# Rescheduling of the attention tile loop (value-matrix setup, weighting, denominators) and retuning of the median search's start and work split

A Trainium2 kernel in raw Bass, reviewed for correctness before it was run.

## The reference

~~~python
import numpy as np
import jax
import jax.numpy as jnp
def _softmax(x, axis=-1):
    return jax.nn.softmax(x, axis=axis)
def _gelu(x):
    return jax.nn.gelu(x, approximate=True)
def _silu(x):
    return jax.nn.silu(x)
def _sigmoid(x):
    return jax.nn.sigmoid(x)
def _layernorm(x, axis=-1, eps=1e-5):
    m = jnp.mean(x, axis=axis, keepdims=True)
    v = jnp.var(x, axis=axis, keepdims=True)
    return (x - m) / jnp.sqrt(v + eps)
def _scatter_add(tgt, idx, src, axis=0):
    return tgt.at[idx].add(src)
def _segment_sum(src, seg, n):
    return jax.ops.segment_sum(src, seg, n)
kernel_name = 'mk_conv_seq_d2_conv_nchw64_d1e6c0'
def setup_inputs(seed: int = 0):
    np.random.seed(seed)
    _w = jnp.asarray
    def _rec_inputs():
        import jax
        import jax.numpy as jnp
        _gk = jax.random.key(seed)
        x = 0.000266 + 1 * jax.random.normal(jax.random.fold_in(_gk, 1), (16, 64, 128, 128), jnp.float32)
        return x
    x = _rec_inputs()
    def _L0_conv_setup():
        import jax, jax.numpy as jnp
        import numpy as np
        L = 1
        U = 2
        Q = 0.5
        NUMTAPS = 7
        KAISER_BETA = 6.0
        def make_kaiser_filter(fc, numtaps, beta=KAISER_BETA):
            m = np.arange(numtaps) - (numtaps - 1) / 2.0
            h = 2.0 * fc * np.sinc(2.0 * fc * m) * np.kaiser(numtaps, beta)
            h = h / h.sum()
            return h.astype(np.float32)
        def upfirdn2d(x, f, up=1, down=1, padding=0, gain=1.0):
            B, C, H, W = x.shape
            if up > 1:
                x = x.reshape(B, C, H, 1, W, 1)
                x = jnp.pad(x, ((0, 0), (0, 0), (0, 0), (0, up - 1), (0, 0), (0, up - 1)))
                x = x.reshape(B, C, H * up, W * up)
            p = int(padding)
            if p > 0:
                x = jnp.pad(x, ((0, 0), (0, 0), (p, p), (p, p)))
            fk = (f * jnp.asarray(gain, x.dtype) ** 0.5)[::-1].astype(x.dtype)
            k = fk.shape[0]
            Hc, Wc = (x.shape[2], x.shape[3])
            xf = x.reshape(B * C, 1, Hc, Wc)
            xf = jax.lax.conv_general_dilated(xf, fk.reshape(1, 1, 1, k), (1, 1), 'VALID')
            xf = jax.lax.conv_general_dilated(xf, fk.reshape(1, 1, k, 1), (1, 1), 'VALID')
            x = xf.reshape(B, C, xf.shape[2], xf.shape[3])
            if down > 1:
                x = x[:, :, ::down, ::down]
            return x
        key = jax.random.key(seed)
        x = jax.random.normal(key, (16, 64, 128, 128), dtype=jnp.float32)
        fc = 1.0 / (2.0 * L * U)
        lpf = jnp.asarray(make_kaiser_filter(fc, NUMTAPS))
        return {'x': x, 'lpf': lpf}
    _L0_conv_all = _L0_conv_setup()
    _L0_conv_in = {k: v for k, v in _L0_conv_all.items() if k in ('lpf', )}
    del _L0_conv_all
    def _L1_conv_setup():
        import jax, jax.numpy as jnp
        import numpy as np
        from jax import lax
        B, C, H, W = (4, 64, 128, 128)
        NUM_HEADS = 4
        D = C // NUM_HEADS
        SR1, SR2 = (8, 16)
        RED = 4
        EPS = 1e-05
        def _layernorm(x, gamma, beta):
            mu = jnp.mean(x, axis=-1, keepdims=True)
            var = jnp.var(x, axis=-1, keepdims=True)
            return (x - mu) * lax.rsqrt(var + EPS) * gamma + beta
        def _conv(x, w, stride, pad='VALID', groups=1):
            return lax.conv_general_dilated(x, w, (stride, stride), pad, dimension_numbers=('NCHW', 'OIHW', 'NCHW'), feature_group_count=groups)
        def _forward(x, fg_w1, fg_w2, q_w, q_b, sr1_w, sr1_b, ln1_g, ln1_b, kv1_w, kv1_b, sr2_w, sr2_b, ln2_g, ln2_b, kv2_w, kv2_b, dw_w, proj_w, proj_b):
            b, c, h, w = x.shape
            n = h * w
            spec = jnp.fft.rfft2(x, norm='ortho')
            mag = jnp.abs(spec)
            hid = jax.nn.gelu(jnp.einsum('bchw,oc->bohw', mag, fg_w1), approximate=False)
            gate = jax.nn.sigmoid(jnp.einsum('bchw,oc->bohw', hid, fg_w2))
            x_gated = jnp.fft.irfft2(spec * gate, s=(h, w), norm='ortho')
            xf = x + x_gated
            x_flat = xf.reshape(b, c, n).transpose(0, 2, 1)
            q = (x_flat @ q_w + q_b).reshape(b, n, NUM_HEADS, D).transpose(0, 2, 1, 3)
            def kv_path(sr_w, sr_b, ln_g, ln_b, kv_w, kv_b, stride):
                xs = _conv(xf, sr_w, stride) + sr_b[None, :, None, None]
                _, _, hs, ws = xs.shape
                xs_flat = _layernorm(xs.reshape(b, c, hs * ws).transpose(0, 2, 1), ln_g, ln_b)
                kv = xs_flat @ kv_w + kv_b
                k, v = (kv[..., :c], kv[..., c:])
                v_sp = v.transpose(0, 2, 1).reshape(b, c, hs, ws)
                v_sp = _conv(v_sp, dw_w, 1, pad=((1, 1), (1, 1)), groups=c)
                v = v_sp.reshape(b, c, hs * ws).transpose(0, 2, 1)
                return (k, v)
            k1, v1 = kv_path(sr1_w, sr1_b, ln1_g, ln1_b, kv1_w, kv1_b, SR1)
            k2, v2 = kv_path(sr2_w, sr2_b, ln2_g, ln2_b, kv2_w, kv2_b, SR2)
            k = jnp.concatenate([k1, k2], axis=1)
            v = jnp.concatenate([v1, v2], axis=1)
            nk = k.shape[1]
            k = k.reshape(b, nk, NUM_HEADS, D).transpose(0, 2, 1, 3)
            v = v.reshape(b, nk, NUM_HEADS, D).transpose(0, 2, 1, 3)
            scale = D ** (-0.5)
            attn = jax.nn.softmax(jnp.einsum('bhqd,bhkd->bhqk', q, k) * scale, axis=-1)
            out = jnp.einsum('bhqk,bhkd->bhqd', attn, v)
            out = out.transpose(0, 2, 1, 3).reshape(b, n, c)
            out = out @ proj_w + proj_b
            return out.transpose(0, 2, 1).reshape(b, c, h, w) + x
        key = jax.random.key(seed)
        ks = jax.random.split(key, 20)
        g = lambda i, shape, s=0.02: jax.random.normal(ks[i], shape, dtype=jnp.float32) * s
        inp = {'x': jax.random.normal(ks[0], (B, C, H, W), dtype=jnp.float32), 'fg_w1': g(1, (C // RED, C)), 'fg_w2': g(2, (C, C // RED)), 'q_w': g(3, (C, C)), 'q_b': g(4, (C,)), 'sr1_w': g(5, (C, C, SR1, SR1)), 'sr1_b': g(6, (C,)), 'ln1_g': 1.0 + g(7, (C,), 0.1), 'ln1_b': g(8, (C,), 0.1), 'kv1_w': g(9, (C, 2 * C)), 'kv1_b': g(10, (2 * C,)), 'sr2_w': g(11, (C, C, SR2, SR2)), 'sr2_b': g(12, (C,)), 'ln2_g': 1.0 + g(13, (C,), 0.1), 'ln2_b': g(14, (C,), 0.1), 'kv2_w': g(15, (C, 2 * C)), 'kv2_b': g(16, (2 * C,)), 'dw_w': g(17, (C, 1, 3, 3)), 'proj_w': g(18, (C, C)), 'proj_b': g(19, (C,))}
        return inp
    _L1_conv_all = _L1_conv_setup()
    _L1_conv_in = {k: v for k, v in _L1_conv_all.items() if k in ('fg_w1', 'fg_w2', 'q_w', 'q_b', 'sr1_w', 'sr1_b', 'ln1_g', 'ln1_b', 'kv1_w', 'kv1_b', 'sr2_w', 'sr2_b', 'ln2_g', 'ln2_b', 'kv2_w', 'kv2_b', 'dw_w', 'proj_w', 'proj_b', )}
    del _L1_conv_all
    return {
        "x": x,
        "L0_conv_lpf": _L0_conv_in["lpf"],
        "L1_conv_fg_w1": _L1_conv_in["fg_w1"],
        "L1_conv_fg_w2": _L1_conv_in["fg_w2"],
        "L1_conv_q_w": _L1_conv_in["q_w"],
        "L1_conv_q_b": _L1_conv_in["q_b"],
        "L1_conv_sr1_w": _L1_conv_in["sr1_w"],
        "L1_conv_sr1_b": _L1_conv_in["sr1_b"],
        "L1_conv_ln1_g": _L1_conv_in["ln1_g"],
        "L1_conv_ln1_b": _L1_conv_in["ln1_b"],
        "L1_conv_kv1_w": _L1_conv_in["kv1_w"],
        "L1_conv_kv1_b": _L1_conv_in["kv1_b"],
        "L1_conv_sr2_w": _L1_conv_in["sr2_w"],
        "L1_conv_sr2_b": _L1_conv_in["sr2_b"],
        "L1_conv_ln2_g": _L1_conv_in["ln2_g"],
        "L1_conv_ln2_b": _L1_conv_in["ln2_b"],
        "L1_conv_kv2_w": _L1_conv_in["kv2_w"],
        "L1_conv_kv2_b": _L1_conv_in["kv2_b"],
        "L1_conv_dw_w": _L1_conv_in["dw_w"],
        "L1_conv_proj_w": _L1_conv_in["proj_w"],
        "L1_conv_proj_b": _L1_conv_in["proj_b"],
    }
def reference(x, L0_conv_lpf, L1_conv_fg_w1, L1_conv_fg_w2, L1_conv_q_w, L1_conv_q_b, L1_conv_sr1_w, L1_conv_sr1_b, L1_conv_ln1_g, L1_conv_ln1_b, L1_conv_kv1_w, L1_conv_kv1_b, L1_conv_sr2_w, L1_conv_sr2_b, L1_conv_ln2_g, L1_conv_ln2_b, L1_conv_kv2_w, L1_conv_kv2_b, L1_conv_dw_w, L1_conv_proj_w, L1_conv_proj_b):
    import jax
    import jax.numpy as jnp
    def _L0_conv_ref(x, lpf):
        import jax, jax.numpy as jnp
        import numpy as np
        L = 1
        U = 2
        Q = 0.5
        NUMTAPS = 7
        KAISER_BETA = 6.0
        def make_kaiser_filter(fc, numtaps, beta=KAISER_BETA):
            m = np.arange(numtaps) - (numtaps - 1) / 2.0
            h = 2.0 * fc * np.sinc(2.0 * fc * m) * np.kaiser(numtaps, beta)
            h = h / h.sum()
            return h.astype(np.float32)
        def upfirdn2d(x, f, up=1, down=1, padding=0, gain=1.0):
            B, C, H, W = x.shape
            if up > 1:
                x = x.reshape(B, C, H, 1, W, 1)
                x = jnp.pad(x, ((0, 0), (0, 0), (0, 0), (0, up - 1), (0, 0), (0, up - 1)))
                x = x.reshape(B, C, H * up, W * up)
            p = int(padding)
            if p > 0:
                x = jnp.pad(x, ((0, 0), (0, 0), (p, p), (p, p)))
            fk = (f * jnp.asarray(gain, x.dtype) ** 0.5)[::-1].astype(x.dtype)
            k = fk.shape[0]
            Hc, Wc = (x.shape[2], x.shape[3])
            xf = x.reshape(B * C, 1, Hc, Wc)
            xf = jax.lax.conv_general_dilated(xf, fk.reshape(1, 1, 1, k), (1, 1), 'VALID')
            xf = jax.lax.conv_general_dilated(xf, fk.reshape(1, 1, k, 1), (1, 1), 'VALID')
            x = xf.reshape(B, C, xf.shape[2], xf.shape[3])
            if down > 1:
                x = x[:, :, ::down, ::down]
            return x
        B, C, H, W = x.shape
        q_in = jnp.quantile(x.reshape(B, C, -1), Q, axis=-1)
        x = x + jax.nn.relu(-q_in)[:, :, None, None]
        padding = lpf.shape[0] - 1
        y = upfirdn2d(x, lpf, up=U, padding=padding, gain=float(U) ** 2)
        y = jnp.maximum(y, 0.0)
        y = upfirdn2d(y, lpf, down=U, padding=0, gain=1.0)
        return y
    def _L1_conv_ref(x, fg_w1, fg_w2, q_w, q_b, sr1_w, sr1_b, ln1_g, ln1_b, kv1_w, kv1_b, sr2_w, sr2_b, ln2_g, ln2_b, kv2_w, kv2_b, dw_w, proj_w, proj_b):
        import jax, jax.numpy as jnp
        import numpy as np
        from jax import lax
        B, C, H, W = (4, 64, 128, 128)
        NUM_HEADS = 4
        D = C // NUM_HEADS
        SR1, SR2 = (8, 16)
        RED = 4
        EPS = 1e-05
        def _layernorm(x, gamma, beta):
            mu = jnp.mean(x, axis=-1, keepdims=True)
            var = jnp.var(x, axis=-1, keepdims=True)
            return (x - mu) * lax.rsqrt(var + EPS) * gamma + beta
        def _conv(x, w, stride, pad='VALID', groups=1):
            return lax.conv_general_dilated(x, w, (stride, stride), pad, dimension_numbers=('NCHW', 'OIHW', 'NCHW'), feature_group_count=groups)
        def _forward(x, fg_w1, fg_w2, q_w, q_b, sr1_w, sr1_b, ln1_g, ln1_b, kv1_w, kv1_b, sr2_w, sr2_b, ln2_g, ln2_b, kv2_w, kv2_b, dw_w, proj_w, proj_b):
            b, c, h, w = x.shape
            n = h * w
            spec = jnp.fft.rfft2(x, norm='ortho')
            mag = jnp.abs(spec)
            hid = jax.nn.gelu(jnp.einsum('bchw,oc->bohw', mag, fg_w1), approximate=False)
            gate = jax.nn.sigmoid(jnp.einsum('bchw,oc->bohw', hid, fg_w2))
            x_gated = jnp.fft.irfft2(spec * gate, s=(h, w), norm='ortho')
            xf = x + x_gated
            x_flat = xf.reshape(b, c, n).transpose(0, 2, 1)
            q = (x_flat @ q_w + q_b).reshape(b, n, NUM_HEADS, D).transpose(0, 2, 1, 3)
            def kv_path(sr_w, sr_b, ln_g, ln_b, kv_w, kv_b, stride):
                xs = _conv(xf, sr_w, stride) + sr_b[None, :, None, None]
                _, _, hs, ws = xs.shape
                xs_flat = _layernorm(xs.reshape(b, c, hs * ws).transpose(0, 2, 1), ln_g, ln_b)
                kv = xs_flat @ kv_w + kv_b
                k, v = (kv[..., :c], kv[..., c:])
                v_sp = v.transpose(0, 2, 1).reshape(b, c, hs, ws)
                v_sp = _conv(v_sp, dw_w, 1, pad=((1, 1), (1, 1)), groups=c)
                v = v_sp.reshape(b, c, hs * ws).transpose(0, 2, 1)
                return (k, v)
            k1, v1 = kv_path(sr1_w, sr1_b, ln1_g, ln1_b, kv1_w, kv1_b, SR1)
            k2, v2 = kv_path(sr2_w, sr2_b, ln2_g, ln2_b, kv2_w, kv2_b, SR2)
            k = jnp.concatenate([k1, k2], axis=1)
            v = jnp.concatenate([v1, v2], axis=1)
            nk = k.shape[1]
            k = k.reshape(b, nk, NUM_HEADS, D).transpose(0, 2, 1, 3)
            v = v.reshape(b, nk, NUM_HEADS, D).transpose(0, 2, 1, 3)
            scale = D ** (-0.5)
            attn = jax.nn.softmax(jnp.einsum('bhqd,bhkd->bhqk', q, k) * scale, axis=-1)
            out = jnp.einsum('bhqk,bhkd->bhqd', attn, v)
            out = out.transpose(0, 2, 1, 3).reshape(b, n, c)
            out = out @ proj_w + proj_b
            return out.transpose(0, 2, 1).reshape(b, c, h, w) + x
        return _forward(x, fg_w1, fg_w2, q_w, q_b, sr1_w, sr1_b, ln1_g, ln1_b, kv1_w, kv1_b, sr2_w, sr2_b, ln2_g, ln2_b, kv2_w, kv2_b, dw_w, proj_w, proj_b)
    def _gn(v, G=32, eps=1e-5):
        B_, C_, H_, W_ = v.shape
        g = v.reshape(B_, G, C_ // G, H_, W_)
        m = jnp.mean(g, axis=(2, 3, 4), keepdims=True)
        s = jnp.var(g, axis=(2, 3, 4), keepdims=True)
        return ((g - m) / jnp.sqrt(s + eps)).reshape(v.shape)
    def _ln_c(v, eps=1e-6):
        m = jnp.mean(v, axis=1, keepdims=True)
        s = jnp.var(v, axis=1, keepdims=True)
        return (v - m) / jnp.sqrt(s + eps)
    def _ln_t(v, eps=1e-5):
        m = jnp.mean(v, axis=-1, keepdims=True)
        s = jnp.var(v, axis=-1, keepdims=True)
        return (v - m) / jnp.sqrt(s + eps)
    def _to_tokens(v):
        B_, C_, H_, W_ = v.shape
        return v.reshape(B_, C_, H_ * W_).transpose(0, 2, 1)
    def _from_tokens(t, like):
        B_, C_, H_, W_ = like.shape
        return t.transpose(0, 2, 1).reshape(B_, C_, H_, W_)
    x = _L0_conv_ref(x, L0_conv_lpf)
    x = _L1_conv_ref(x, L1_conv_fg_w1, L1_conv_fg_w2, L1_conv_q_w, L1_conv_q_b, L1_conv_sr1_w, L1_conv_sr1_b, L1_conv_ln1_g, L1_conv_ln1_b, L1_conv_kv1_w, L1_conv_kv1_b, L1_conv_sr2_w, L1_conv_sr2_b, L1_conv_ln2_g, L1_conv_ln2_b, L1_conv_kv2_w, L1_conv_kv2_b, L1_conv_dw_w, L1_conv_proj_w, L1_conv_proj_b)
    return x
_drawn_inputs = setup_inputs
def setup_inputs(seed=0):
    import zlib
    import numpy as np
    out = dict(_drawn_inputs(seed))
    spreads = {}
    factors = {'L1_conv_fg_w1': 8.0,
     'L1_conv_fg_w2': 8.0,
     'L1_conv_q_w': 8.0,
     'L1_conv_q_b': 8.0,
     'L1_conv_sr1_w': 8.0,
     'L1_conv_sr1_b': 8.0,
     'L1_conv_ln1_g': 8.0,
     'L1_conv_ln1_b': 8.0,
     'L1_conv_kv1_w': 8.0,
     'L1_conv_kv1_b': 8.0,
     'L1_conv_sr2_w': 8.0,
     'L1_conv_sr2_b': 35.538,
     'L1_conv_ln2_g': 8.0,
     'L1_conv_ln2_b': 8.0,
     'L1_conv_kv2_w': 8.0,
     'L1_conv_kv2_b': 24.511,
     'L1_conv_dw_w': 8.0,
     'L1_conv_proj_w': 8.0,
     'L1_conv_proj_b': 8.0}
    for name, (base, spread) in spreads.items():
        noise = np.random.default_rng([zlib.crc32(name.encode()), seed]).standard_normal(out[name].shape)
        drawn = base * np.exp(spread * noise) if base else spread * noise
        out[name] = jnp.asarray(drawn.astype(out[name].dtype))
    for name, factor in factors.items():
        out[name] = (out[name] * factor).astype(out[name].dtype)
    return out
~~~

## The kernel before

This version passed the check below.

Parts that the change does not touch are left out, as marked.

~~~python
from contextlib import ExitStack
import numpy as np
import concourse.bass as bass
from concourse import mybir
F32 = mybir.dt.float32
BF16 = mybir.dt.bfloat16
ALU = mybir.AluOpType
ACT = mybir.ActivationFunctionType
AX = mybir.AxisListType
B, C, S = 16, 64, 128
NPIX = S * S
HALF = NPIX // 2
RANK = NPIX // 2
KH = 65
CK = 87
STEPS = 26
WAITS = 4
ORDER = [*range(33, 65), *range(33), *range(65, 128)]
AHEAD = 2
NP = 4
CUTS = [HALF * i // NP for i in range(NP + 1)]
MIDS = [a + int(0.44 * (b - a)) for a, b in zip(CUTS, CUTS[1:])]
SIGNED = sum(b - m for m, b in zip(MIDS, CUTS[1:]))
REMW = np.array([61, 62, 63, 64, 65, 66, 125, 126, 127])
REMY = np.array([128, 129, 130, 131, 132, 256, 257, 258, 259, 260])
BIG = 1.0e30
SMALL = {}
_off = 0
for _n, _w in (("ident", 128), ("pair", 128), ("ones64", 64), ("cdft", 128), ("sdft", 128), ("nsdft", 128),
               ("fdft", 128), ("edft", 128), ("swap", 128), ("phalf", 128),
               ("ut", 261), ("dt", 384), ("d0", 64), ("d1", 64), ("ur", 80), ("w1", 32), ("w2", 128), ("qw", 128), ("qb", 1),
               ("sr1b", 1), ("sr2b", 1), ("ln1g", 1), ("ln1b", 1), ("ln2g", 1), ("ln2b", 1),
               ("kv1w", 128), ("kv2w", 128), ("k1b", 1), ("v1b", 1), ("k2b", 1), ("v2b", 1),
               ("dw", 9), ("pw", 128)):
    SMALL[_n] = (_off, _w)
    _off += _w
NSMALL = _off
class Queue:
    def __init__(self, sem):
        self.sem, self.count, self.ops, self.seen = sem, 0, [], {}
    def wait(self, *tokens):
        for t in tokens:
            if t is not None and self.seen.get(t[0], 0) < t[1]:
                self.seen[t[0]] = t[1]
                self.ops.append(lambda e, t=t: e.wait_ge(t[0], t[1]))
    def do(self, fn, *tokens, inc=True):
        self.wait(*tokens)
        if not inc:
            self.ops.append(fn)
            return None
        self.count += 1
        self.ops.append(lambda e: fn(e).then_inc(self.sem, 1))
        return (self.sem, self.count)
    def dma(self, sem, n, out, in_, *tokens):
        self.wait(*tokens)
        self.ops.append(lambda e: e.dma_start(out, in_).then_inc(sem, 16))
        return (sem, 16 * n)
    def run(self, e):
        for op in self.ops:
            op(e)
def program(nc, xa, xb, lev, msel, xh, small, sr1w, sr2w, restw, out, nb=B):
    ctx = ExitStack()
    with ctx:
        def sb(name, shape, dt=F32):
            return ctx.enter_context(nc.sbuf_tensor(name, shape, dt))
        def sem(name):
            return ctx.enter_context(nc.semaphore(name))
# ... lines 68 to 72 left out
        Z = sb("Z", [128, C, S])
        R4 = sb("R4", [128, 8448])
        W = sb("Wk", [128, 3072])
# ... lines 76 to 80 left out
        KST = sb("KST", [104, 4, 320], BF16)
        identb = sb("identb", [128, 128], BF16)
        ps = ctx.enter_context(nc.psum_tensor("ps", [128, 8, 512], F32))
# ... lines 84 to 91 left out
        XH = [(R4, R2)[k // 4][:, o:o + 1024].rearrange("p (c w) -> p c w", c=8)
              for k, o in enumerate([0, 1024, 2048, 3072, 4352, 5376, 6400, 7424])]
        RE = R1[:, 0:C * KH].rearrange("p (c k) -> p c k", c=C)
        IM = R1[:, C * KH:2 * C * KH].rearrange("p (c k) -> p c k", c=C)
        MAG = R4[:, 0:66 * C].rearrange("p (k c) -> p k c", c=C)
        GATE = R4[:, 66 * C:132 * C].rearrange("p (k c) -> p k c", c=C)
        MAGT = R2[:, 0:33 * 128]
        HID = R2[0:32, 33 * 128:66 * 128]
        XF = R2[:, 0:S * C].rearrange("p (w c) -> p w c", c=C)
        XFT = R4[:, 0:64 * S].rearrange("p (v h) -> p v h", h=S)
        PB = R1[:, :].rearrange("p (b k n) -> p b k n", b=2, k=10)
        T1 = [W[:, 261 * i:261 * i + 261] for i in range(2)]
        Y = [W[:, 522 + 522 * i:1044 + 522 * i].rearrange("p (j n) -> p j n", j=2) for i in range(2)]
        VT = [W[:, 1566 + 261 * i:1827 + 261 * i] for i in range(2)]
        YR = [W[0:80, 2088 + 261 * i:2349 + 261 * i] for i in range(2)]
        T1R = W[0:72, 2610:2871]
        dr = R4[0:80, 7296:8320].rearrange("p (k n) -> p k n", k=8)
        XR = [W[:, 2872 + 72 * i:2944 + 72 * i].rearrange("p (g w) -> p g w", g=8) for i in range(2)]
        V = [R4[0:CK, 4224 + 1536 * i:5760 + 1536 * i].rearrange("p (i g n) -> p i g n", i=3, g=4) for i in range(2)]
        S1 = [W[:, 512 * i:512 * i + 512].rearrange("p (g k) -> p g k", g=4) for i in range(2)]
        SQR = [W[:, 1024 + 260 * i:1284 + 260 * i].rearrange("p (g k) -> p g k", g=4) for i in range(2)]
        SQI = [W[:, 1544 + 260 * i:1804 + 260 * i].rearrange("p (g k) -> p g k", g=4) for i in range(2)]
        A1 = [W[:, 512 * i:512 * i + 512].rearrange("p (g k) -> p g k", g=4) for i in range(2)]
        A2 = [W[:, 1024 + 512 * i:1536 + 512 * i].rearrange("p (g k) -> p g k", g=4) for i in range(2)]
        RR = [W[:, 2048 + 512 * i:2560 + 512 * i] for i in range(2)]
        XS, XQ, XN, KK = (R2[0:64, 320 * i:320 * i + 320] for i in range(4))
        VS = R2[0:64, 1280:1664]
        KS = R2[0:64, 1664:2144].bitcast(BF16).rearrange("p (l k) -> p l k", l=3)
        VX = R2[:, 2944:3328].rearrange("p (b k) -> p b k", b=12)
        XP = R2[:, 2944:3264]
        VP1 = R2[0:64, 2144:2468].rearrange("p (a b) -> p a b", a=18)
        VP2 = R2[0:64, 2468:2568].rearrange("p (a b) -> p a b", a=10)
        QL = R2[:, 3328:4352].bitcast(BF16)
        TAP1 = R1[:, 0:2048].rearrange("p (t o) -> p t o", o=64)
        TAP2 = R1[:, 2048:10240].rearrange("p (t o) -> p t o", o=64)
        QH = R5[:, 0:1024].bitcast(BF16)
        QM = R5[:, 1024:2048].bitcast(BF16)
        QS = [R6[0:104, 4096 * i:4096 * i + 4096].bitcast(BF16)
              .rearrange("p (h n) -> p h n", h=4) for i in range(2)]
        QS.append(R2[0:104, 4352:8448].bitcast(BF16).rearrange("p (h n) -> p h n", h=4))
        MX = [R2[:, 2576 + 16 * i:2592 + 16 * i].rearrange("p (a b) -> p a b", a=4) for i in range(2)]
        M8 = [R2[:, 2608 + 16 * i:2624 + 16 * i].bitcast(BF16).rearrange("p (a b c) -> p a b c", a=4, c=2)
              for i in range(2)]
        RD = [R2[:, 2640 + 16 * i:2656 + 16 * i].rearrange("p (a b) -> p a b", a=4) for i in range(2)]
        RX = [R2[:, 512 * i:512 * i + 512] for i in range(2)]
        MR = [W[0:8, 2560 + 256 * i:2816 + 256 * i].bitcast(BF16) for i in range(2)]
        OR = [W[:, 512 * i:512 * i + 512] for i in range(2)]
        ON = W[:, 1024:1536]
        RS = [W[:, 1536 + 512 * i:2048 + 512 * i] for i in range(2)]
# ... lines 141 to 163 left out
        def median(pe, act, dve, pool, t_xc, bank, bk, after):
# ... lines 165 to 185 left out
            for k in range(STEPS):
                mid = mids[:, k % 2:k % 2 + 1]
                b = dve.do(lambda e, k=k, mid=mid: e.tensor_tensor(mid, lo, hs[:, k + 1:k + 2], ALU.add), a, a2, up)
                for i in range(NP):
                    o0, o1, o2 = CUTS[i], MIDS[i], CUTS[i + 1]
                    a = dve.do(lambda e, i=i, o0=o0, o1=o1, mid=mid: e.tensor_scalar(
                        junk[:, 0:o1 - o0], xc[:, o0:o1], mid, None, ALU.is_le, ALU.add, accum_out=cnt[:, i:i + 1]),
                        b, *t_xc, after, free, a)
                    s_ = act.do(lambda e, i=i, o1=o1, o2=o2, mid=mid: e.activation(
                        junka[:, 0:o2 - o1], xc[:, o1:o2], ACT.Sign, bias=mid, scale=-1.0,
                        accum_out=cnt[:, NP + i:NP + i + 1]), b, *t_xc, after, free, s_)
                    if i == 0 and up is not None:
                        up = dve.do(lambda e: e.tensor_tensor(hi, hi, lift, ALU.min), up)
                    yield
                pe.do(lambda e: e.matmul(P0(NP), lhsT=c("pair"), rhs=cnt[:, 0:NP], start=True, stop=False),
                      a, s_, bk[0], inc=False)
                free = p = pe.do(lambda e: e.matmul(P0(NP), lhsT=c("phalf"), rhs=cnt[:, NP:2 * NP], start=False, stop=True))
                a = bk[0] = dve.do(lambda e: e.tensor_reduce(g, P0(NP), axis=AX.X, op=ALU.add), p)
# ... lines 204 to 225 left out
            a = dve.do(lambda e: e.tensor_reduce(pm[:, 0:1], mm, axis=AX.X, op=ALU.min), a)
            sw = pe.do(lambda e: e.transpose(ps[0:1, bank, 384:512], pm[:, 0:1], c("ident")), a, bk[0])
            a = bk[0] = dve.do(lambda e: e.tensor_copy(row[:, :], ps[0:1, bank, 384:512]), sw)
            a = dve.do(lambda e: e.tensor_tensor(row[:, 0:64], row[:, 0:64], row[:, 64:128], ALU.min), a)
# ... lines 230 to 237 left out
            a = dve.do(lambda e: e.tensor_scalar(q, q, -1.0, 0.0, ALU.mult, ALU.max), a)
            a = dve.do(lambda e: e.tensor_scalar(dg, c("ident", 64)[:, 0:64], q, None, ALU.mult), a)
            yield
            p = pe.do(lambda e: e.matmul(ps[:, bank, 448:512], lhsT=ones[:, :], rhs=dg, start=True, stop=True), a, bk[0])
# ... lines 242 to 244 left out
        def loop(it):
# ... lines 246 to 248 left out
            BA, BC, BT = [0], [3, 4], [5]
# ... lines 250 to 273 left out
            for n in range(C + 6):
                open_[0] = n >= WAITS
                if n % 8 == 0 and n < C:
                    rest_in(n // 8)
                if n < C:
# ... lines 279 to 284 left out
                if 0 <= m < C:
                    k, vb, x = m % 2, (m // 4) % 2, m % len(BT)
                    for i in range(3):
                        p = pe.do(lambda e, i=i, k=k, x=x: e.transpose(ps[0:CK, BT[x], 128 * i:128 * i + 128],
                                                                       VT[k][:, CK * i:CK * i + CK], c("ident")),
                                  tC[m], fT[x], inc=i == 2)
                    freeVT[k] = p
                    tV[m] = fT[x] = dve.do(lambda e, m=m, vb=vb, x=x: e.tensor_copy(
                        V[vb][:, :, m % 4, :], ps[0:CK, BT[x], 0:384].rearrange("p (i n) -> p i n", i=3)), p, freeV[vb])
                m = n - 1
                if 0 <= m < C:
# ... lines 296 to 298 left out
                    for j in range(2):
                        p = pe.do(lambda e, j=j, k=k: e.matmul(ps[:, 1 + j, 0:261], lhsT=ut[:, 128 * j:128 * j + 128],
                                                               rhs=T1[k], start=True, stop=True), tA[m], fB, inc=j == 1)
                    freeT[k] = p
                    tB[m] = fB = act.do(lambda e, k=k: e.activation(Y[k], ps[:, 1:3, 0:261], ACT.Relu, scale=4.0),
# ... lines 304 to 307 left out
                m = n - 5
                if 0 <= m < C and m % 4 == 3:
                    gq, vb = m // 4, (m // 4) % 2
                    for i in range(3):
                        p = pe.do(lambda e, i=i, vb=vb: e.matmul(ps[:, 6, :], lhsT=dt[:, i, :], rhs=V[vb][:, i, :, :],
                                                                 start=i == 0, stop=i == 2), tV[m], fD, inc=i == 2)
                    freeV[vb] = p
                    tZ[gq] = fD = dve.do(lambda e, gq=gq: e.tensor_copy(
                        Z[:, 4 * gq:4 * gq + 4, :], ps[:, 6, :].rearrange("p (g w) -> p g w", g=4)), p, (s_out, 16))
                m = n - 2
                if 0 <= m < C:
                    k, r, x = m % 2, m // 8, m % len(BC)
                    for j in range(2):
                        o = slice(64 * j, 64 * j + 64)
                        pe.do(lambda e, k=k, j=j, o=o, x=x: e.matmul(ps[o, BC[x], 0:261], lhsT=c(f"d{j}"), rhs=Y[k][:, j, :],
                                                                start=True, stop=False), tB[m], tR[r], fC[x], inc=False)
                    for j in range(2):
                        o = slice(64 * j, 64 * j + 64)
                        p = pe.do(lambda e, k=k, m=m, r=r, o=o, x=x: e.matmul(ps[o, BC[x], 0:261], lhsT=dr[:, m % 8, o], rhs=YR[r % 2],
                                                                         start=False, stop=True), inc=j == 1)
                    freeY[k] = p
                    if m % 8 == 7:
                        freeYR[r % 2] = p
                    tC[m] = fC[x] = dve.do(lambda e, k=k, x=x: e.tensor_copy(VT[k], ps[:, BC[x], 0:261]), p, freeVT[k])
                slot(1 if n % 3 else 0)
            last_of = {1: fB, 2: fB, 6: fD, **dict(zip(BA, fA)), **dict(zip(BC, fC)), **dict(zip(BT, fT))}
            f1, fr, fi = ([last_of[b], last_of[b + 1]] for b in (0, 2, 4))
            lD = last_of[6]
# ... lines 336 to 338 left out
            for n in range(17):
                slot(1)
                if n < 16:
                    k = n % 2
                    for i in range(4):
                        p = pe.do(lambda e, n=n, i=i, k=k: e.matmul(
                            ps[:, k, 128 * i:128 * i + 128], lhsT=Z[:, 4 * n + i, :], rhs=c("fdft"),
                            start=True, stop=True), tZ[n], f1[k], inc=i == 3)
                    tS[n] = f1[k] = dve.do(lambda e, k=k: e.tensor_copy(
                        S1[k], ps[:, k, :].rearrange("p (g k) -> p g k", g=4)), p, freeS[k], freeT[0], freeT[1], freeY[0], freeY[1], freeVT[0], freeVT[1])
                m = n - 1
                if m >= 0:
# ... lines 351 to 353 left out
                    pe.do(lambda e, k=k, pr=pr: e.matmul(pr, lhsT=c("cdft"), rhs=S1[k][:, :, 0:65],
                                                         start=True, stop=False), tS[m], fr[k], fi[k], inc=False)
                    p1 = pe.do(lambda e, k=k, pr=pr: e.matmul(pr[:, :, 1:64], lhsT=c("sdft"), rhs=S1[k][:, :, 65:128],
                                                              start=False, stop=True))
                    pe.do(lambda e, k=k, pi=pi: e.matmul(pi, lhsT=c("nsdft"), rhs=S1[k][:, :, 0:65],
                                                         start=True, stop=False), inc=False)
                    p2 = pe.do(lambda e, k=k, pi=pi: e.matmul(pi[:, :, 1:64], lhsT=c("cdft"), rhs=S1[k][:, :, 65:128],
                                                              start=False, stop=True))
# ... lines 362 to 375 left out
            for grp in range(9):
                k = grp % 2
                np_ = 4 if grp < 8 else 1
                for i in range(np_):
                    p = pe.do(lambda e, grp=grp, i=i, k=k: e.transpose(
                        ps[:, 5 + k, 128 * i:128 * i + 128],
                        MAG[:, 2 * (4 * grp + i):2 * (4 * grp + i) + 2, :].rearrange("p k c -> p (k c)"),
                        c("ident")), tq, mz, bk[k], inc=i == np_ - 1)
                bk[k] = dve.do(lambda e, grp=grp, np_=np_, k=k: e.tensor_copy(
                    MAGT[:, 512 * grp:512 * grp + 128 * np_], ps[:, 5 + k, 0:128 * np_]), p, freeT[0], freeT[1], tX[7])
                tT.append(bk[k])
            lT = bk
            bk = [f1[0], f1[1]]
            tH = []
            for grp in range(9):
# ... lines 391 to 394 left out
                bk[k] = act.do(lambda e, grp=grp, k=k, w=w: e.activation(HID[:, 512 * grp:512 * grp + w],
                                                                         ps[0:32, k, 0:w], ACT.Gelu), p)
                tH.append(bk[k])
                slot(1)
            lH = bk
            bk = [fr[0], fr[1]]
            tG = None
            for grp in range(9):
                k, np_ = grp % 2, 4 if grp < 8 else 1
                for i in range(np_):
                    pp = 4 * grp + i
                    p = pe.do(lambda e, pp=pp, i=i, k=k: e.matmul(
                        ps[:, 2 + k, 128 * i:128 * i + 128], lhsT=HID[:, 128 * pp:128 * pp + 128], rhs=c("w2", 32),
                        start=True, stop=True), tH[grp], bk[k], inc=i == np_ - 1)
                tG = bk[k] = act.do(lambda e, grp=grp, np_=np_, k=k: e.activation(
                    GATE[:, 8 * grp:8 * grp + 2 * np_, :].rearrange("p k c -> p (k c)"),
# ... lines 411 to 418 left out
            for n in range(18):
# ... lines 420 to 434 left out
                if 0 <= m < 16:
                    k = m % 2
                    for i in range(4):
                        o = ps[:, k, 128 * i:128 * i + 128]
                        pe.do(lambda e, o=o, i=i, k=k: e.matmul(o, lhsT=A1[k][:, i, :], rhs=c("cdft"),
                                                                start=True, stop=False), *tP[m], bI[k], inc=False)
                        p = pe.do(lambda e, o=o, i=i, k=k: e.matmul(o, lhsT=A2[k][:, i, :], rhs=c("sdft"),
                                                                    start=False, stop=True), inc=i == 3)
                    freeA[k] = p
                    tRR[m] = bI[k] = act.do(lambda e, k=k: e.activation(RR[k], ps[:, k, :], ACT.Copy), p, freeR[k])
# ... lines 445 to 449 left out
                    freeR[k] = p
                    slot(1)
                    tX[m] = bJ[k] = dve.do(lambda e, m=m, k=k: e.tensor_tensor(
                        XF[:, :, 4 * m:4 * m + 4].rearrange("p w g -> p g w"),
                        ps[:, 2 + k, :].rearrange("p (g w) -> p g w", g=4), Z[:, 4 * m:4 * m + 4, :], ALU.add), p)
            lJ, lI = bJ, bI
            t_w2[0] = sp.dma(s_w2[0], 1, TAP2[:, 0:33, :], sr2w[:, 0:33, :], *tP[15])
            t_w2[2] = sp.dma(s_w2[2], 1, TAP2[:, 65:128, :], sr2w[:, 65:128, :])
            for _ in med:
                pass
            bk = [lT[0], lT[0], lT[1], done[0]]
            tF = []
            for grp in range(16):
                k = grp % 4
                for i in range(4):
                    v = 4 * grp + i
                    p = pe.do(lambda e, v=v, i=i, k=k: e.transpose(
                        ps[:, 4 + k, 128 * i:128 * i + 128], XF[:, 2 * v:2 * v + 2, :].rearrange("p w c -> p (w c)"),
                        c("ident")), tX[15], bk[k], inc=i == 3)
                o = XFT[:, 4 * grp:4 * grp + 4, :]
                src = ps[:, 4 + k, :].rearrange("p (v h) -> p v h", h=S)
                if k % 2:
                    bk[k] = act.do(lambda e, o=o, src=src: e.activation(o, src, ACT.Copy), p, a2, a4, tX[15])
                else:
                    bk[k] = dve.do(lambda e, o=o, src=src: e.tensor_copy(o, src), p, a2, a4, tX[15])
            lF = bk[2:4]
            NU = 8
            b6, b7 = lF[0], lF[1]
            tL, tN, tE, tQm, tU, tMD, tR1, tM8 = {}, {}, {}, {}, {}, {}, {}, {}
            freeU, freeP, freeOR, freeRS, freeMX, freeM8, freeON, freeRD = {}, [None] * 2, [None] * 2, [None] * 2, \
                [None] * 2, [None] * 2, None, [None] * 2
            oo, _ = SMALL["qw"]
            def stage(g, j):
                nonlocal b6
                v0, o = 16 * g + 4 * j, 512 * j
                p = pe.do(lambda e: e.matmul(ps[:, 6, :], lhsT=c("qw"), rhs=XFT[:, v0:v0 + 4, :], start=True, stop=True),
                          b6, lF[0], lF[1])
                gone = [tL[u][0] for u in (2 * g - 2, 2 * g - 1) if u >= 0]
                a = act.do(lambda e: e.activation(QH[:, o:o + 512], ps[:, 6, :], ACT.Identity, bias=c("qb")),
                           p, p1, *gone)
                r = RS[j % 2]
                a = b6 = dve.do(lambda e: e.scalar_tensor_tensor(r, ps[:, 6, :], c("qb"), QH[:, o:o + 512],
                                                                 ALU.add, ALU.subtract), a, freeRS[j % 2])
                a = pool.do(lambda e: e.tensor_copy(QM[:, o:o + 512], r), a, *gone)
                freeRS[j % 2] = pool.do(lambda e: e.tensor_tensor(QL[:, o:o + 512], r, QM[:, o:o + 512], ALU.subtract), a)
                tQm[g] = freeRS[j % 2]
            def load_unit(u, a=0, b=24):
                g, par, k = u // 2, u % 2, u % 3
                for n in range(a, b):
                    r, h = n // 4, n % 4
                    r0 = 64 * par + 16 * h
                    t_ = sp.dma(s_qs[k], 24 * (u // 3) + n + 1, QS[k][16 * r:16 * r + 16, h, :],
                                (QH, QH, QH, QM, QM, QL)[r][r0:r0 + 16, :], tQm[g], freeU.get(u - 3))
                tL[u] = (t_,)
            def maxima(u, s4, i):
                t = 4 * u + s4
                k, h0, blk_, bq = t % 2, 2 * (i % 2), i // 2, i % 2
                for r in range(2):
                    q = QS[u % 3][0:96, h0 + r, 512 * s4 + 128 * blk_:512 * s4 + 128 * blk_ + 128]
                    p = pe.do(lambda e, q=q, r=r: e.matmul(ps[:, 2 + 2 * bq + r, 0:320], lhsT=q, rhs=KST[0:96, h0 + r, :],
                                                           start=True, stop=True),
                              tL[u][0], tK, bM[bq], inc=r == 1)
                bM[bq] = dve.do(lambda e: e.tensor_reduce(MX[k][:, blk_, h0:h0 + 2],
                                                          ps[:, 2 + 2 * bq:4 + 2 * bq, 0:320], axis=AX.X, op=ALU.max), p)
            def split_max(u, s4):
                t = 4 * u + s4
                k = t % 2
                a = dve.do(lambda e: e.tensor_copy(M8[k][:, :, :, 0], MX[k]), *bM, freeM8[k])
                tM8[t] = dve.do(lambda e: e.tensor_tensor(M8[k][:, :, :, 1], MX[k], M8[k][:, :, :, 0], ALU.subtract), a)
            def lay_max(u, s4):
                nonlocal b6
                t = 4 * u + s4
                k, a = t % 2, tM8[t]
                pb = ps[:, 6, 0:256].bitcast(BF16)
                for i in range(4):
                    p = pe.do(lambda e, i=i: e.transpose(pb[0:8, 128 * i:128 * i + 128],
                                                         M8[k][:, i, :, :].rearrange("p a b -> p (a b)"), identb[:, :]),
                              a, b6, inc=i == 3)
                freeM8[k] = p
                a = b6 = act.do(lambda e: e.activation(MR[k], pb[0:8, :], ACT.Copy), p, tN.get(t - 2))
                n = 4 * (t // 2)
                for h in range(4):
                    n += 1
                    tN[t] = sp.dma(s_m[k], n, QS[u % 3][96:104, h, 512 * s4:512 * s4 + 512], MR[k], a, freeU.get(u - 3))
            def scores(t, w):
                u, s4, k, g2 = t // 4, t % 4, t % 2, w % 2
                if w < 8:
                    h, c0 = w // 2, 128 * (w % 2)
                    p = pe.do(lambda e: e.matmul(ps[:, g2, :], lhsT=KST[:, h, c0:c0 + 128],
                                                 rhs=QS[u % 3][:, h, 512 * s4:512 * s4 + 512], start=True, stop=True),
                              tN[t], tL[u][0], bS[g2])
                else:
                    for r in range(2):
                        h = 2 * (w - 8) + r
                        p = pe.do(lambda e, h=h, r=r: e.matmul(
                            ps[64 * r:64 * r + 64, g2, :], lhsT=KST[:, h, 256:320],
                            rhs=QS[u % 3][:, h, 512 * s4:512 * s4 + 512], start=True, stop=True), bS[g2], inc=r == 1)
                if w == 9:
                    freeU[u] = p
                tE[t] = bS[g2] = act.do(lambda e: e.activation(PB[:, k, w, :], ps[:, g2, :], ACT.Exp),
                                        p, freeP[k])
            def weigh(t, i):
                nonlocal b7
                k = t % 2
                for h in range(4):
                    src = 2 * h + i if i < 2 else 8 + h // 2
                    p = pe.do(lambda e, h=h, src=src: e.matmul(
                        ps[32 * h:32 * h + 32, 7, :], lhsT=VX[:, 4 * i + h, :], rhs=PB[:, k, src, :],
                        start=i == 0, stop=i == 2), tE[t], b7, tV, inc=i == 2 and h == 3)
                if i == 2:
                    freeP[k] = p
                    tU[t] = b7 = act.do(lambda e: e.activation(OR[k], ps[:, 7, :], ACT.Copy), p, freeOR[k])
            def denominators(t):
                nonlocal b6
                k = t % 2
                for i in range(4):
                    p = pe.do(lambda e, i=i: e.transpose(ps[:, 6, 128 * i:128 * i + 128], OR[k][:, 128 * i:128 * i + 128],
                                                         c("ident")), tU[t], b6, inc=i == 3)
                b6 = dve.do(lambda e: e.reciprocal(
                    RD[k], ps[:, 6, :].rearrange("p (a h d) -> p a h d", a=4, h=4)[:, :, :, 16]), p, tR1.get(t - 2))
# ... lines 570 to 572 left out
            def normalise(t):
                nonlocal b6
                k = t % 2
                for i in range(4):
                    p = pe.do(lambda e, i=i: e.transpose(ps[:, 6, 128 * i:128 * i + 128], RX[k][:, 128 * i:128 * i + 128],
                                                         c("ident")), tR1[t], b6, inc=i == 3)
                freeRD[k] = p
                freeOR[k] = tMD[t] = b6 = dve.do(lambda e: e.tensor_tensor(ON, OR[k], ps[:, 6, :], ALU.mult), p, freeON)
            def project_out(t):
                nonlocal b6, freeON
                u, s4 = t // 4, t % 4
                w0 = 2 * (16 * (u // 2) + 4 * s4) + u % 2
                for i in range(4):
                    p = pe.do(lambda e, i=i: e.matmul(ps[:, 6, 128 * i:128 * i + 128], lhsT=ON[:, 128 * i:128 * i + 128],
                                                      rhs=c("pw"), start=True, stop=True), tMD[t], b6, inc=i == 3)
                freeON = p
                zz = Z[:, :, w0:w0 + 7:2].rearrange("p c w -> p w c")
# ... lines 590 to 592 left out
            def conv1():
                for n in range(32):
                    i, j, r = n // 4, n % 4, 64 * (n % 2)
                    p = pe.do(lambda e, n=n, i=i, j=j, r=r: e.matmul(
                        ps[r:r + 64, 0, 0:256].rearrange("p (a b) -> p a b", a=16), lhsT=TAP1[:, n, :],
                        rhs=XFT[:, j::4, i::8], start=n < 2, stop=n >= 30), *lF, lI[0], t_w1, inc=n == 31)
                return p
            def conv2(part):
                for x in range(32 * part, 32 * part + 32):
                    n = ORDER[x]
                    i, j, r = n // 8, n % 8, 64 * (x % 2)
                    p = pe.do(lambda e, n=n, i=i, j=j, r=r, x=x: e.matmul(
                        ps[r:r + 64, 1, 0:64].rearrange("p (a b) -> p a b", a=8), lhsT=TAP2[:, n, :],
                        rhs=XFT[:, j::8, i::16], start=x < 2, stop=x >= 126), lI[1],
                        t_w2[0 if n < 33 else 1 if n < 65 else 2], inc=x == 127)
                return p
            stage(0, 0)
# ... lines 610 to 653 left out
            for h in range(4):
                for l in range(3):
                    p = pe.do(lambda e, h=h, l=l: e.matmul(ps[0:96, h % 2, 0:320], lhsT=selk[:, l, h, :],
                                                           rhs=KS[:, l, :], start=l == 0, stop=l == 2),
                              a, tap[1], fK[h % 2], inc=l == 2)
                tK = fK[h % 2] = act.do(lambda e, h=h: e.activation(KST[0:96, h, :], ps[0:96, h % 2, 0:320], ACT.Copy), p)
            for i, (s0, s1, n, vp, w) in enumerate(segs):
                dst = VS[:, 0:256] if n == "1" else VS[:, 256:320]
                dst = dst.rearrange("p (a b) -> p a b", a=w)
                o9, _ = SMALL["dw"]
                av, before = tap[i], [tap[1], tap[1]]
                for t9 in range(9):
                    dx, dy = t9 // 3, t9 % 3
                    sc = cst[0:64, o9 + 3 * dy + dx:o9 + 3 * dy + dx + 1]
                    win = vp[:, dx:dx + w, dy:dy + w]
                    part = (XS, XN)[t9 % 2][:, 0:w * w].rearrange("p (a b) -> p a b", a=w) if t9 else dst
                    m = pool.do(lambda e, part=part, win=win, sc=sc: e.tensor_scalar(part, win, sc, None, ALU.mult),
                                before[t9 % 2], av if t9 == 0 else None)
                    if t9:
                        m = before[t9 % 2] = pool.do(lambda e, dst=dst, part=part: e.tensor_tensor(dst, dst, part, ALU.add),
                                                     m, av)
                    av = m
            av = pool.do(lambda e: e.tensor_copy(VS[:, 320:384], VS[:, 256:320]), av)
            pe.wait(tK, (dve.sem, dve.count))
            bS, bM = [None, None], [None, None]
            for s4 in range(AHEAD):
                for i in range(8):
                    maxima(0, s4, i)
                split_max(0, s4)
                lay_max(0, s4)
            for i in range(3):
                p = pe.do(lambda e, i=i: e.transpose(ps[:, 7, 64 * i:64 * i + 64], VS[:, 128 * i:128 * i + 128],
                                                     c("ident", 64)[:, 0:64]), av, b7, inc=i == 2)
            a0 = [dve.do(lambda e: e.memset(VX[:, 0:8, 16:32], 1.0)), dve.do(lambda e: e.memset(VX[:, 8:12, :], 0.0)),
                  dve.do(lambda e: e.memset(VX[:, 0:8, 0:16], 0.0))]
            for r in range(2):
                a0.append(dve.do(lambda e, r=r: e.memset(VX[64 * r:64 * r + 64, 8 + r:12:2, 16:32], 1.0), *a0))
            for i in range(2):
                dve.do(lambda e, i=i: e.tensor_copy(
                    VX[:, 4 * i:4 * i + 4, 0:16], ps[:, 7, 64 * i:64 * i + 64].rearrange("p (h d) -> p h d", h=4)), p, *a0)
            for r in range(2):
                tV = dve.do(lambda e, r=r: e.tensor_copy(
                    VX[64 * r:64 * r + 64, 8 + r:12:2, 0:16],
                    ps[64 * r:64 * r + 64, 7, 128:192].rearrange("p (h d) -> p h d", h=4)[:, r::2, :]))
            b7 = tV
            load_unit(1)
            last, late, tH = None, None, {}
            NT = 4 * NU
            for t in range(NT + 2):
                u, s4 = t // 4, t % 4
                nu, ns = (t + AHEAD) // 4, (t + AHEAD) % 4
                live, prev, done2 = t < NT, 0 <= t - 1 < NT, t >= 2
                todo = [lambda i=i: maxima(nu, ns, i) for i in range(8)] if nu < NU and live else []
                stages = u // 2 + 1 if live and u % 2 == 0 and s4 in (1, 2) and u // 2 + 1 < 4 else 0
                def some():
                    if todo:
                        todo.pop(0)()
                for w in range(10):
                    if live:
                        scores(t, w)
                    if w == 0 and late:
                        split_max(*late)
                    if w < 8:
                        some()
                    if w == 1 and prev:
                        weigh(t - 1, 0)
                    if w == 1 and late:
                        lay_max(*late)
                    if w == 2 and done2:
                        normalise(t - 2)
                    if w == 3 and prev:
                        weigh(t - 1, 1)
                    if w == 4 and done2:
                        last = project_out(t - 2)
                    if w == 6 and prev:
                        weigh(t - 1, 2)
                    if w in (5, 7) and stages:
                        stage(stages, 2 * s4 - 2 + (w - 5) // 2)
                    if w == 9 and prev:
                        denominators(t - 1)
                    if w == 9 and live and u == 6:
                        for k in (2 * s4, 2 * s4 + 1):
                            tH[k] = load_image(sp, it, k, tQm[3], freeU[5])
                        if s4 == 3:
                            t_dr = load_rest(sp)
                    if w == 9 and live and u == 7:
                        if s4 == 0:
                            t_a = load_next(sp, it, 0, freeU[6])
                        for k in (2 * s4, 2 * s4 + 1):
                            add_median(pool, k, tH[k], done[0])
                    if w == 9 and live:
                        if u % 2 == 0 and s4 == 3 and u + 2 < NU:
                            load_unit(u + 2, 0, 12)
                        if u % 2 and s4 == 0 and u + 1 < NU:
                            load_unit(u + 1, 12, 24)
                        if u % 2 and s4 and u + 2 < NU:
                            load_unit(u + 2, 8 * s4 - 8, 8 * s4)
                late = (nu, ns) if nu < NU and live else None
            sp.wait(t_dr, t_a, last)
            sp.ops.append(lambda e: e.sem_clear(s_out))
            sp.ops.append(lambda e: e.dma_start(ob.rearrange("a h n -> (a h) n"),
                                                Z[:, :, :].rearrange("p c w -> p (c w)")).then_inc(s_out, 16))
        def finish():
            with nc.Block() as blk:
# ... lines 758 to 774 left out
        dve.do(lambda e: e.tensor_copy(KST[96:104, :, :].rearrange("p a b -> p (a b)"), R2[96:104, 2000:3280]), t_l2)
        dve.do(lambda e: e.tensor_copy(identb[:, :], c("ident")), t_c)
        o1 = dve.do(lambda e: e.memset(ones[:, :], 1.0))
        dve.ops.append(lambda e: e.memset(st[:, 60:61], 0.0).then_inc(s_out, 16))
        pe.wait(t_c, o1)
        done.clear()
# ... lines 781 to 785 left out
        sp.wait(done[0])
        sp.ops.append(lambda e: e.sem_clear(s_xc[0]))
        load_next(again, B - 1, 0)
        again.wait((s_xc[0], 32))
        sp.ops.append(again.run)
        finish()
        clear(s_c)
# ... lines 793 to 798 left out
def host_layout(inp):
# ... lines 800 to 806 left out
    r = 1 / np.sqrt(128.0)
    put("ident", np.eye(128))
    put("pair", (n[:, None] % 64 == n[None, :] % 64) * 1.0)
    put("ones64", np.full((64, 64), 1 / 64))
# ... lines 811 to 850 left out
    put("qb", np.tile(g["q_b"], 2).reshape(128, 1))
# ... lines 852 to 873 left out
def kernel(**inputs):
# ... lines 875 to 878 left out
    args = [nc.dram_tensor(k, a.shape, F32, kind="ExternalInput").ap() for k, a in arrays.items()]
    args.append(nc.dram_tensor("out_dram", (B, S, C * S), F32, kind="ExternalOutput").ap())
# ... lines 881 to 884 left out
~~~

## The change

The change takes the preparation of the value matrix `VX` off the path before the first attention tile. It becomes a helper, `values()`, issued late in tile 0, so that scores and exponentials start without waiting for GpSimd's depthwise convolution. The per-tile slots for weighting, denominators and normalisation are regrouped in the ten-step loop. The median search starts two channels later (`WAITS = 6`), and its split between VectorE counting and ScalarE sign sums moves from 0.44 to 0.46 to balance the two engines.

~~~diff
--- before.py
+++ after.py
@@ -13,14 +13,14 @@
 RANK = NPIX // 2
 KH = 65
 CK = 87
 STEPS = 26
-WAITS = 4
+WAITS = 6
 ORDER = [*range(33, 65), *range(33), *range(65, 128)]
 AHEAD = 2
 NP = 4
 CUTS = [HALF * i // NP for i in range(NP + 1)]
-MIDS = [a + int(0.44 * (b - a)) for a, b in zip(CUTS, CUTS[1:])]
+MIDS = [a + int(0.46 * (b - a)) for a, b in zip(CUTS, CUTS[1:])]
 SIGNED = sum(b - m for m, b in zip(MIDS, CUTS[1:]))
 REMW = np.array([61, 62, 63, 64, 65, 66, 125, 126, 127])
 REMY = np.array([128, 129, 130, 131, 132, 256, 257, 258, 259, 260])
 BIG = 1.0e30
@@ -473,8 +473,9 @@
                 else:
                     bk[k] = dve.do(lambda e, o=o, src=src: e.tensor_copy(o, src), p, a2, a4, tX[15])
             lF = bk[2:4]
             NU = 8
+            tV = None
             b6, b7 = lF[0], lF[1]
             tL, tN, tE, tQm, tU, tMD, tR1, tM8 = {}, {}, {}, {}, {}, {}, {}, {}
             freeU, freeP, freeOR, freeRS, freeMX, freeM8, freeON, freeRD = {}, [None] * 2, [None] * 2, [None] * 2, \
                 [None] * 2, [None] * 2, None, [None] * 2
@@ -510,8 +511,25 @@
                                                            start=True, stop=True),
                               tL[u][0], tK, bM[bq], inc=r == 1)
                 bM[bq] = dve.do(lambda e: e.tensor_reduce(MX[k][:, blk_, h0:h0 + 2],
                                                           ps[:, 2 + 2 * bq:4 + 2 * bq, 0:320], axis=AX.X, op=ALU.max), p)
+            def values():
+                nonlocal b7, tV
+                for i in range(3):
+                    p = pe.do(lambda e, i=i: e.transpose(ps[:, 7, 64 * i:64 * i + 64], VS[:, 128 * i:128 * i + 128],
+                                                         c("ident", 64)[:, 0:64]), av, b7, inc=i == 2)
+                a0 = [dve.do(lambda e: e.memset(VX[:, 0:8, 16:32], 1.0)), dve.do(lambda e: e.memset(VX[:, 8:12, :], 0.0)),
+                      dve.do(lambda e: e.memset(VX[:, 0:8, 0:16], 0.0))]
+                for r in range(2):
+                    a0.append(dve.do(lambda e, r=r: e.memset(VX[64 * r:64 * r + 64, 8 + r:12:2, 16:32], 1.0), *a0))
+                for i in range(2):
+                    dve.do(lambda e, i=i: e.tensor_copy(
+                        VX[:, 4 * i:4 * i + 4, 0:16], ps[:, 7, 64 * i:64 * i + 64].rearrange("p (h d) -> p h d", h=4)), p, *a0)
+                for r in range(2):
+                    tV = dve.do(lambda e, r=r: e.tensor_copy(
+                        VX[64 * r:64 * r + 64, 8 + r:12:2, 0:16],
+                        ps[64 * r:64 * r + 64, 7, 128:192].rearrange("p (h d) -> p h d", h=4)[:, r::2, :]))
+                b7 = tV
             def split_max(u, s4):
                 t = 4 * u + s4
                 k = t % 2
                 a = dve.do(lambda e: e.tensor_copy(M8[k][:, :, :, 0], MX[k]), *bM, freeM8[k])
@@ -680,23 +698,8 @@
                 for i in range(8):
                     maxima(0, s4, i)
                 split_max(0, s4)
                 lay_max(0, s4)
-            for i in range(3):
-                p = pe.do(lambda e, i=i: e.transpose(ps[:, 7, 64 * i:64 * i + 64], VS[:, 128 * i:128 * i + 128],
-                                                     c("ident", 64)[:, 0:64]), av, b7, inc=i == 2)
-            a0 = [dve.do(lambda e: e.memset(VX[:, 0:8, 16:32], 1.0)), dve.do(lambda e: e.memset(VX[:, 8:12, :], 0.0)),
-                  dve.do(lambda e: e.memset(VX[:, 0:8, 0:16], 0.0))]
-            for r in range(2):
-                a0.append(dve.do(lambda e, r=r: e.memset(VX[64 * r:64 * r + 64, 8 + r:12:2, 16:32], 1.0), *a0))
-            for i in range(2):
-                dve.do(lambda e, i=i: e.tensor_copy(
-                    VX[:, 4 * i:4 * i + 4, 0:16], ps[:, 7, 64 * i:64 * i + 64].rearrange("p (h d) -> p h d", h=4)), p, *a0)
-            for r in range(2):
-                tV = dve.do(lambda e, r=r: e.tensor_copy(
-                    VX[64 * r:64 * r + 64, 8 + r:12:2, 0:16],
-                    ps[64 * r:64 * r + 64, 7, 128:192].rearrange("p (h d) -> p h d", h=4)[:, r::2, :]))
-            b7 = tV
             load_unit(1)
             last, late, tH = None, None, {}
             NT = 4 * NU
             for t in range(NT + 2):
@@ -710,24 +713,28 @@
                         todo.pop(0)()
                 for w in range(10):
                     if live:
                         scores(t, w)
+                    if t == 0 and w == 8:
+                        values()
                     if w == 0 and late:
                         split_max(*late)
                     if w < 8:
                         some()
                     if w == 1 and prev:
                         weigh(t - 1, 0)
                     if w == 1 and late:
                         lay_max(*late)
+                    if w == 3 and prev:
+                        weigh(t - 1, 1)
                     if w == 2 and done2:
                         normalise(t - 2)
-                    if w == 3 and prev:
-                        weigh(t - 1, 1)
                     if w == 4 and done2:
                         last = project_out(t - 2)
                     if w == 6 and prev:
                         weigh(t - 1, 2)
+                    if w == 9 and prev:
+                        denominators(t - 1)
                     if w in (5, 7) and stages:
                         stage(stages, 2 * s4 - 2 + (w - 5) // 2)
                     if w == 9 and prev:
                         denominators(t - 1)
~~~

## The check

The check is the build for the chip, then a run in the instruction-level simulator with its race detector on. The run must end, and the outputs must be finite and agree with the reference within bounds. The ways it can end:

A. it passes
B. a data race: two accesses to the same memory (SBUF, PSUM or DRAM) that nothing orders, a PSUM bank conflict among them
C. a semaphore race: a wait that different increments can meet, or an increment or clear that is not ordered with a wait and can change what the wait sees
D. deadlock or hang: instructions wait on each other for ever, whether the build finds the cycle, the simulator stops, or the run times out
E. NaN or inf turns up in an output or on the way
F. wrong values: finite, but they differ from the reference by more than the check allows
G. a read of memory that was never written or still holds another tile's data, or an access out of bounds
H. the build refuses the kernel: no space, an operand or instruction that the hardware rules do not allow, or a check of the builder such as low-precision accumulation
I. the chip stops the program with an error

## The review, before the run

**Denominators (least trusted).** After the edit the `w` loop holds `if w == 9 and prev: denominators(t - 1)` twice: once added above the `stage` line, once kept below it. `stage` runs only at w 5 and 7, so at w = 9 the two calls are back to back. Every tile 0..31 therefore computes its denominators twice.

Trace tile 0 at t = 1, with k = 0:
- Call 1: PE transposes `OR[0]` into bank 6. VectorE writes `RD[0]` by `reciprocal`, and b6 is that token. The omitted lines that follow must expand `RD[k]` into `RX[k]` and set `tR1[t]`, since `normalise` transposes `RX[k]` after waiting on `tR1[t]`.
- Call 2: PE transposes again, waiting on `tU[0]` and b6 (the first reciprocal). VectorE then writes `RD[0]` again, waiting on `p` and `tR1.get(t - 2)`.

For both calls that last token is `tR1.get(-2)`, which is None. For a later tile it is the expansion of tile t-2. Nothing makes the second `reciprocal` wait for the first call's expansion, which is still reading `RD[k]`. The path is reciprocal 1 → PE transposes → reciprocal 2, and the expansion hangs off reciprocal 1 as a separate branch.

The expansion is likely not on VectorE. The explicit `tR1.get(t - 2)` on a VectorE write strongly suggests another engine, probably GpSimd. One VectorE write-after-read pair carries no token of its own here: `maxima` overwrites `MX[k]` with no explicit token for `split_max`. Queue order would not settle the case if the expansion were on GpSimd.

Both reciprocals produce the same numbers, so values would survive. The unordered read and write remain.

`normalise` waits on the second `tR1[t]`. Bank 6 stays chained through b6.

**values().**
- `tV` and b7 are nonlocal. `tV = None` comes after the earlier dictionary `tV` was last used, since its tokens are evaluated at emission. The first `weigh(0, 0)` is emitted at t = 1, w = 1, after `values()` at t = 0, w = 8.
- Bank 7: the transposes wait on `av` and b7. `weigh` waits on both b7 and `tV`, which are the last copy.
- `VX` (R2 2944:3328) shares space with `XP`. The memsets now come later in VectorE's queue than before, so no ordering is lost.
- `VS` (1280:1664) is clear of `RX` (0:1024). `RX` does overlay `XS`/`XQ`/`XN`, but its first write follows `tU[0]`, hence `weigh`, `tV` and `av`.
- The scores emitted before `values()` no longer wait on `av`. They write banks 0–1, and the exponentials write R1. GpSimd's depthwise work touches R2 and constants, and `pe.wait(tK, (dve.sem, dve.count))` still guards the banks.

**Deadlock and counts.** Each `do` token names an already emitted instruction, and `Queue.count` follows the additional instructions. Moving `values()` and repeating `denominators` create no cycle and no miscounted wait.

**weigh(t-1, 1).** Only its source position changed. w = 3 still follows w = 2, so the instruction order is the same.

**Median.** Each 2048-column part now splits 942/1106 instead of 901/1147. `SIGNED` is recomputed from `MIDS`, giving 4424. The scratch declarations are not shown; ScalarE's needed width shrinks and VectorE's grows by 41. `WAITS` only delays generator steps, and `for _ in med: pass` drains the rest before bank 7 is reused.

**Shapes, dtypes, numerics.** The moved instructions keep their operands, and `VX` is still fully written before it is read. No new source of NaN appears.

Chances: A 9%, B 83%, C 2%, D 1%, E 0.5%, F 2%, G 1%, H 1%, I 0.5%.
Forecast: B.

## The result

The version failed with a data race.

~~~text
RaceCondition: Single-core race (core 0)
WRITE(R2) without proper synchronization with prior op READ(R2) which is Pool instruction #209, but this WRITE is only synchronized with Pool instructions through #204.
Prior Instruction I-1971 :  PL TensorCopy wait:S[s_act]>=327 out=[dt.float32@R2_set:[[8448, 128], [1, 512]]] in=[dt.float32@R2_set+2640:[[8448, 128], [1, 16], [0, 32]]]  update:S[s_pool]++1
Current Instruction I-4990 : DVE Reciprocal wait:S[s_pe]>=520 out=[dt.float32@R2_set+2640:[[8448, 128], [1, 16]]] in=[dt.float32@ps_set+3088:[[4096, 128], [32, 16]]]  update:S[s_dve]++1
~~~

## The repair

A later version passed the same check. Against the failing version:

~~~diff
--- before.py
+++ after.py
@@ -730,20 +730,18 @@
                         normalise(t - 2)
                     if w == 4 and done2:
                         last = project_out(t - 2)
                     if w == 6 and prev:
                         weigh(t - 1, 2)
                     if w == 9 and prev:
                         denominators(t - 1)
                     if w in (5, 7) and stages:
                         stage(stages, 2 * s4 - 2 + (w - 5) // 2)
-                    if w == 9 and prev:
-                        denominators(t - 1)
                     if w == 9 and live and u == 6:
                         for k in (2 * s4, 2 * s4 + 1):
                             tH[k] = load_image(sp, it, k, tQm[3], freeU[5])
                         if s4 == 3:
                             t_dr = load_rest(sp)
                     if w == 9 and live and u == 7:
                         if s4 == 0:
                             t_a = load_next(sp, it, 0, freeU[6])
                         for k in (2 * s4, 2 * s4 + 1):
~~~

## Why

**The fault.** After the change, the ten-step `w` loop holds this pair twice:

`if w == 9 and prev:`
`    denominators(t - 1)`

The `stage` line between the two copies runs only at w 5 and 7. At w = 9 the calls are therefore back to back, and each tile's denominators are computed twice.

**The tool's operands match.**
- `RD[0]` is `R2[:, 2640:2656]`, the 16 columns at `R2_set+2640`.
- The current instruction, a VectorE Reciprocal, reads `ps_set+3088`. That is bank 6 (6 × 512 = 3072) plus column 16, 16 elements at step 32, which is the `[:, :, :, 16]` view in `denominators`.
- The prior instruction, a GpSimd TensorCopy, reads the same 16 columns, each repeated 32 times, and writes 512 columns at `R2_set`, which is `RX[0]`. This is the expansion that belongs to `denominators`. Its own lines are left out above.

**Order of events for one tile.**
- Call 1: PE transposes `OR[k]`, VectorE writes `RD[k]`, and GpSimd expands it into `RX[k]`.
- Call 2: PE transposes again, waiting on `tU[t]` and on `b6`, the first reciprocal. VectorE then writes `RD[k]` again, waiting on `p` and `tR1.get(t - 2)`.

That last token is the expansion two tiles back, or None for tiles 0 and 1. It is the right guard for one reciprocal per tile. It says nothing about the expansion that call 1 has just queued. The only new wait is on PE, as the message shows: `wait:S[s_pe]>=520`. The tokens of PE's second transposes, `tU[t]` and `b6`, do not reach the expansion on GpSimd.

**The numbers 204 and 209.** Suppose the omitted lines give one GpSimd instruction per expansion and no others here. VectorE's last tie to GpSimd before tile 0's denominators is `av`, reached through the transposes in `values()`. At t = 1 two `stage` calls follow, with two GpSimd instructions each, and then the first expansion. That is 4 + 1 = 5 past `av`, and 209 − 204 = 5. Tiles 8 and 16 would give the same distance. Tile 0 is the first such place, but the message does not name a tile.

**The repair.** It deletes the lower copy of the pair and keeps the one above `stage`. Because the `w` values differ, where the surviving copy stands makes no difference. Each tile now writes its `RD[k]` once. The next write to it is tile t + 2's, which waits on tile t's expansion through `tR1.get(t - 2)`. This cures the race, because the unguarded second writer no longer exists.

**Not involved.** `values()`, `tV = None`, `WAITS = 6`, the 0.46 split and the moved `weigh(t - 1, 1)` all stay in the repaired version, which passed.

**Not settled.** The omitted expansion lines do not show why the TensorCopy carries `wait:S[s_act]>=327`, nor its full list of waits.

## On a chip

Probably no wrong values. By the code, both reciprocals read transposes of the same unchanged `OR[k]`, so the second writes the same numbers over the first while GpSimd may still be reading, at the cost of repeated work. The Trainium skill's "Trainium Architecture — The Big Picture" calls unsynchronised access to the same memory by two engines a real hazard in general; nothing shown tests this same-value case on a chip.

## The review in hindsight

The review was right in letter and in cause. The deciding step was to compare `w == 9` on both copies of `denominators(t - 1)` with `w in (5, 7)` on the `stage` line between them, and then to ask what the second reciprocal waits for. It found that `tR1.get(t - 2)` covers only an older tile and that "the expansion hangs off reciprocal 1 as a separate branch".

The expansion's engine was in lines left out above. The review inferred GpSimd because a VectorE write carried an explicit token, while VectorE's own reuse of `MX[k]` carried none. The tool's `PL TensorCopy` confirms it.

Its clearing of `values()`, the median settings and the moved `weigh` also held, since all of them remain in the passing version. It might have added the count from `av` through the `stage` instructions to the expansion, which fits the tool's 204 and 209, but nothing in the forecast depended on it.

## What to carry to other kernels

When a schedule of guarded calls is edited by moving lines, check that each moved call was also removed from its old place, and evaluate the guards to see whether both copies run. A reuse token written for a buffer's next turn, such as `tR1.get(t - 2)`, protects one write per turn; that token does not guard a second write in the same turn against a reader on another engine. An unordered write is still a race to the race detector when it repeats the values already there.
